# A change to a kernel

A Trainium2 kernel in Tile. Each change is traced through the code before it is run; then its result is given, and at the end why.

## The inputs

From the reference program:

~~~python
kernel_name = 'mk_flamingo_gated_d4_seqx_r4_e4d695'
~~~

The reference program's inputs, by name, type and shape:

~~~text
x: float32 [2, 1024, 256]
ctx_1024: float32 [2, 77, 256]
mask_1x1xSxS2_bk1: bool [1, 1, 1024, 77]
mask_SxS2_ik0: int32 [1024, 77]
g_xattn: float32 [4]
g_ffn: float32 [4]
L0_xattn_Wq: float32 [256, 256]
L0_xattn_bq: float32 [256]
L0_xattn_Wk: float32 [256, 256]
L0_xattn_bk: float32 [256]
L0_xattn_Wv: float32 [256, 256]
L0_xattn_bv: float32 [256]
L0_xattn_Wo: float32 [256, 256]
L0_xattn_bo: float32 [256]
L0_ffn_gate_w: float32 [8, 256]
L0_ffn_gate_b: float32 [8]
L0_ffn_w1: float32 [8, 256, 1024]
L0_ffn_b1: float32 [8, 1024]
L0_ffn_w3: float32 [8, 256, 1024]
L0_ffn_b3: float32 [8, 1024]
L0_ffn_w2: float32 [8, 512, 256]
L0_ffn_b2: float32 [8, 256]
L0_ffn_sw1: float32 [256, 1024]
L0_ffn_sb1: float32 [1024]
L0_ffn_sw3: float32 [256, 1024]
L0_ffn_sb3: float32 [1024]
L0_ffn_sw2: float32 [512, 256]
L0_ffn_sb2: float32 [256]
L1_xattn_Wq: float32 [256, 256]
L1_xattn_bq: float32 [256]
L1_xattn_Wk: float32 [256, 256]
L1_xattn_bk: float32 [256]
L1_xattn_Wv: float32 [256, 256]
L1_xattn_bv: float32 [256]
L1_ffn_Wg: float32 [256, 16]
L1_ffn_w1: float32 [16, 256, 1024]
L1_ffn_w2: float32 [16, 1024, 256]
L2_xattn_Wq: float32 [256, 256]
L2_xattn_bq: float32 [256]
L2_xattn_Wk: float32 [256, 256]
L2_xattn_bk: float32 [256]
L2_xattn_Wv: float32 [256, 256]
L2_xattn_bv: float32 [256]
L2_xattn_Wo: float32 [256, 256]
L2_xattn_bo: float32 [256]
L2_ffn_w1: float32 [1024, 256]
L2_ffn_b1: float32 [1024]
L2_ffn_w2: float32 [256, 1024]
L2_ffn_b2: float32 [256]
L3_xattn_Wq: float32 [256, 256]
L3_xattn_bq: float32 [256]
L3_xattn_Wk: float32 [256, 256]
L3_xattn_bk: float32 [256]
L3_xattn_Wv: float32 [256, 256]
L3_xattn_bv: float32 [256]
L3_xattn_Wo: float32 [256, 256]
L3_xattn_bo: float32 [256]
L3_ffn_gate_w: float32 [256, 8]
L3_ffn_gate_bias: float32 [8]
L3_ffn_w_gate: float32 [8, 256, 128]
L3_ffn_w_up: float32 [8, 256, 128]
L3_ffn_w_down: float32 [8, 128, 256]
L3_ffn_sw_gate: float32 [256, 256]
L3_ffn_sw_up: float32 [256, 256]
L3_ffn_sw_down: float32 [256, 256]
~~~

## The kernel

This version passes the check below. Parts that the changes do not touch are left out, as marked.

~~~python
from contextlib import ExitStack
import concourse.bass as bass
import concourse.tile as tile
from concourse import bass_isa, mybir
from concourse._compat import with_exitstack
from concourse.masks import make_identity
F32 = mybir.dt.float32
BF16 = mybir.dt.bfloat16
I32 = mybir.dt.int32
U8 = mybir.dt.uint8
AF = mybir.ActivationFunctionType
ALU = mybir.AluOpType
AX = mybir.AxisListType
PSUM = bass.MemoryType.PSUM
DRAM = bass.MemoryType.DRAM
P = 128
D = 256
NT = 2048
NTI = 16
NB = 4
TB = 512
NK = 77
NK1 = NK + 1
NH = 16
DH = 16
NST = 8
NEG = -3.0e38
MAGIC = 12582912.0
LN_EPS = 1e-5
Q_EPS = 1e-8
WBIG = 4096
# ... lines 32 to 37 stand in the diff
MATS = (("q", "k", "v", "o"), ("q", "k", "v"), ("q", "qs", "k", "ks", "v", "o"), ("q", "k", "v", "o"))
@with_exitstack
def flamingo_kernel(
    ctx, tc, x, ctxt, mask2, mask3, aw0, aw1, aw2, aw3, bcol, brow, rope, gatew, bcast,
    wbig0, b13, b2all, wbig1, wbig2, b1q, wbig3, out,
):
    nc = tc.nc
    V, S, G, T = nc.vector, nc.scalar, nc.gpsimd, nc.tensor
    const = ctx.enter_context(tc.tile_pool(name="const", bufs=1))
    xpool = ctx.enter_context(tc.tile_pool(name="xres", bufs=1))
    hpool = ctx.enter_context(tc.tile_pool(name="hT", bufs=1))
    wpool = ctx.enter_context(tc.tile_pool(name="wbig", bufs=3))
    apool = ctx.enter_context(tc.tile_pool(name="aw", bufs=1))
    lnp = ctx.enter_context(tc.tile_pool(name="ln", bufs=3))
    gp = ctx.enter_context(tc.tile_pool(name="gate", bufs=2))
    gs1 = ctx.enter_context(tc.tile_pool(name="gatestate", bufs=1))
    dram = ctx.enter_context(tc.tile_pool(name="dram", bufs=1, space=DRAM))
    psA = ctx.enter_context(tc.tile_pool(name="psA", bufs=4, space=PSUM))
    psB = ctx.enter_context(tc.tile_pool(name="psB", bufs=2, space=PSUM))
    def mm(name, dt=F32, cols=512):
        return psA.tile([P, cols], dt, tag="mm", name=name)
    def mm2(name):
        return psB.tile([P, 2, 512], F32, tag="mm2", name=name)
    xs = []
    def load_x(j):
        xb = xpool.tile([P, 4, D], F32, tag=f"x{j}", name=f"x{j}")
        nc.sync.dma_start(out=xb, in_=x[j * TB : (j + 1) * TB, :].rearrange("(k p) d -> p k d", p=P))
        xs.extend(xb[:, k, :] for k in range(4))
    load_x(0)
    ctx_sb = []
    for b in range(2):
        ct = const.tile([NK, D], F32, tag=f"ctx{b}", name=f"ctx{b}")
        nc.scalar.dma_start(out=ct, in_=ctxt[b * NK : (b + 1) * NK, :])
        ctx_sb.append(ct)
    aw_dram = (aw0, aw1, aw2, aw3)
    def load_attn(l):
        n = len(MATS[l])
        w = apool.tile([P, 6, 2, D], F32, tag="aw", name=f"aw{l}")
        nc.sync.dma_start(
            out=w[:, 0:n].rearrange("p n c e -> p (n c e)"), in_=aw_dram[l]
        )
        views = {m: w[:, k] for k, m in enumerate(MATS[l])}
        r = apool.tile([P, 2, D], F32, tag="arow", name=f"arow{l}")
        for k, m in enumerate("vo"):
            if f"{m}{l}" in ROW:
                at = ROW[f"{m}{l}"]
                nc.scalar.dma_start(
                    out=r[:, k], in_=brow.rearrange("o n -> (o n)")[at * D : (at + 1) * D].partition_broadcast(P)
# ... lines 86 to 94 left out
            w = wpool.tile([P, WBIG], F32, tag="wbig", name=f"wbig_{n}")
# ... lines 96 to 112 left out
    G.memset(ones, 1.0)
    nhalf = const.tile([P, NB], F32, tag="nhalf", name="nhalf")
    G.memset(nhalf, -0.5)
    headmask = const.tile([P, 8], F32, tag="headmask", name="headmask")
    G.affine_select(
# ... lines 118 to 120 left out
    G.affine_select(
# ... lines 122 to 136 left out
    G.memset(pick4[:, :, NK:NK1], 0.0)
    V.tensor_copy(pick4[:, :, 0:NK], hsel4.unsqueeze(2).to_broadcast([P, 4, NK]))
    ones2 = const.tile([NK1, 2, 2 * DH], F32, tag="ones2", name="ones2")
    G.memset(ones2, 0.0)
    last = const.tile([NK1, 1], F32, tag="last", name="last")
    G.memset(last, 1.0)
    G.affine_select(
        out=last, in_=last, compare_op=ALU.not_equal, fill=1e-30, base=-NK, pattern=[[0, 1]], channel_multiplier=1,
    )
    for i in range(2):
        V.tensor_copy(ones2[:, i, i * DH : (i + 1) * DH], last.to_broadcast([NK1, DH]))
# ... lines 148 to 156 left out
    def tables():
        nonlocal gw, b13_sb, b2_sb, b1q_sb, ones16, earlier, earlier16, pick, iota_c, tokid, tile128, rev
        nonlocal iota_p, iota_r, iota_t0, place3, within, iota_2p, tile256
# ... lines 160 to 169 left out
        G.memset(ones16, 1.0)
        earlier = const.tile([P, P], F32, tag="earlier", name="earlier")
        G.affine_select(
# ... lines 173 to 179 left out
        G.memset(pick[:, :, NK:NK1], 0.0)
        V.tensor_tensor(
            pick[:, :, 0:NK], hsel.unsqueeze(2).to_broadcast([P, NH, NK]),
            ident[:, 0:NK].unsqueeze(1).to_broadcast([P, NH, NK]), ALU.add,
        )
        def iota_f(name, shape, pattern, base, mult):
            ii = scratch.tile(shape, I32, tag=name + "_i", name=name + "_i")
            G.iota(ii, pattern=pattern, base=base, channel_multiplier=mult)
# ... lines 188 to 192 left out
        tile128 = iota_f("tile128", [P, NTI], [[P, NTI]], 0, 0)
        rev = iota_f("rev", [P, 16], [[-1, 16]], 16, 0)
        iota_p = iota_f("iota_p", [P, 1], [[0, 1]], 0, 1)
# ... lines 196 to 202 left out
        iota_t0 = pairs_of("iota_t0", NF0, NH0)
        place3 = iota_f("place3", [P, NQ0], [[P, NQ0]], 0, 1)
        within = const.tile([P, 16, NTI], F32, tag="within", name="within")
        G.memset(within, 1.0)
        G.memset(within[:, :, 0:1], 0.0)
        iota_2p = const.tile([P, 2], F32, tag="iota_2p", name="iota_2p")
        for k in range(2):
            V.tensor_scalar(iota_2p[:, k : k + 1], iota_p, 2.0, float(k), ALU.mult, ALU.add)
        tile256 = const.tile([P, NTI], F32, tag="tile256", name="tile256")
        V.tensor_scalar(tile256, tile128, 2.0, float(Y0), ALU.mult, ALU.add)
        for l, src, dt in ((2, mask2.bitcast(U8), U8), (3, mask3, I32)):
# ... lines 214 to 220 left out
            left = const.tile([P, NST], F32, tag=f"left{l}", name=f"left{l}")
            V.tensor_reduce(left, add, AX.X, ALU.min)
            V.tensor_scalar(left, left, -1.0, 1.0, ALU.mult, ALU.add)
            V.tensor_scalar(add, add, NEG, None, ALU.mult)
            mskp[l] = (add, left)
        scratch.release()
    gw = b13_sb = b2_sb = b1q_sb = ones16 = earlier = earlier16 = pick = iota_c = tokid = tile128 = rev = None
    iota_p = iota_r = iota_t0 = place3 = within = iota_2p = tile256 = None
    def layernorm(j, tagp, hT, each=None):
# ... lines 230 to 237 left out
        G.tensor_tensor(rs, ve, nhalf, ALU.pow)
        pts = [mm(f"hTp_{tagp}_{j}_{dc}") for dc in range(2)]
        for k in range(4):
# ... lines 241 to 244 left out
            if each is not None:
# ... lines 246 to 252 left out
    def bcl(ap, n):
        return ap.unsqueeze(2).to_broadcast([ap.shape[0], ap.shape[1], n])
    def bcm(ap, n):
        return ap.unsqueeze(1).to_broadcast([ap.shape[0], n, ap.shape[1]])
    def first_max(vals, n, oh, nm, pool=gp):
# ... lines 258 to 264 left out
        V.tensor_tensor(oh, s, bcl(m, n), ALU.is_equal)
    def two_max(vals, n, sel, nm, first=None, second=None, pool=gp):
        nb = vals.shape[1]
        a = pool.tile([P, nb, n], F32, tag=f"tm_a{nb}_{n}", name=f"tm_a_{nm}") if first is None else first
        first_max(vals, n, a, nm + "a", pool)
        rest = pool.tile([P, nb, n], F32, tag=f"tm_r{nb}_{n}", name=f"tm_r_{nm}")
        V.scalar_tensor_tensor(rest, a, NEG, vals, ALU.mult, ALU.add)
        oh = pool.tile([P, nb, n], F32, tag=f"tm_o{nb}_{n}", name=f"tm_o_{nm}") if second is None else second
        first_max(rest, n, oh, nm + "b", pool)
        V.tensor_tensor(sel, a, oh, ALU.add)
    def gate_logits(j, hT, off, n, nm, pl=None):
        pl = mm(f"lg_{nm}_{j}") if pl is None else pl
# ... lines 277 to 313 left out
    def heads_attention(l, ahead=None, behind=None):
        scale = 1.0 if l == 2 else 1.0 / 4.0
        with ExitStack() as st:
# ... lines 317 to 341 left out
            G.memset(kz[:, :, :, :, NK:NK1], 0.0)
# ... lines 343 to 347 left out
            for b in range(2):
# ... lines 349 to 356 left out
                G.memset(va, 0.0)
# ... lines 358 to 367 left out
            G.memset(madd, 0.0)
# ... lines 369 to 372 left out
                rp = wpool.tile([P, 2, NST * P], F32, tag="wbig", name="rope_sb")
# ... lines 374 to 378 left out
            def norm(j):
                if ahead is not None:
# ... lines 381 to 383 left out
                for k in range(4):
                    G.tensor_tensor(xs[4 * j + k], xs[4 * j + k], w["bo"], ALU.add)
# ... lines 386 to 497 left out
            def has(step, j, *rest):
                if 0 <= j < NB:
                    step(j, *rest)
# ... lines 501 to 511 left out
            for j in range(NB):
# ... lines 513 to 528 left out
                if behind is not None:
                    has(behind, j - 1)
            combine(NB - 1, 1)
            finish(NB - 1)
            if behind is not None:
                behind(NB - 1)
# ... lines 535 to 578 left out
            prs[j], dens[j] = pr, den
        def turned(j):
            pp = mm(f"pp{l}_{j}")
            for k in range(4):
                T.transpose(pp[:NK, k * P : (k + 1) * P], prs[j][:, k, :], ident)
            prs[j] = ap3.tile([NK, TB], F32, tag="pT", name=f"pT{l}_{j}", bufs=2)
            S.copy(prs[j], pp[:NK, :])
        def outputs(j):
            for k in range(4):
                i = 4 * j + k
                if k % 2 == 0:
                    po = mm(f"o{l}_{i}")
                half = po[:, (k % 2) * D : (k % 2 + 1) * D]
                T.matmul(half, lhsT=prs[j][:, k * P : (k + 1) * P], rhs=vs[j // 2], start=True, stop=True)
                V.scalar_tensor_tensor(xs[i], half, dens[j][:, k : k + 1], xs[i], ALU.mult, ALU.add)
        return norm, queries, scores, turned, outputs
    def route(nm, pool, pool2, oh, nf, nh, per, low, high):
        nti = oh[0].shape[1]
        n8i = 8 * nti
        def small(tag, shape, dt=F32):
            return pool.tile(shape, dt, tag=f"r_{tag}", name=f"r_{tag}_{nm}")
        sel = small("sel", [P, nti, 8])
        V.tensor_tensor(sel, oh[0], oh[1], ALU.add)
        sv = sel.rearrange("p i e -> p e i")
        pc = mm(f"r_cnt_{nm}")
        T.matmul(pc[:, 0:n8i], lhsT=earlier, rhs=sv, start=True, stop=True)
        pt = mm(f"r_tot_{nm}")
        T.matmul(pt[:, 0:n8i], lhsT=ones, rhs=sv, start=True, stop=True)
        tot = small("tot", [P, 8, nti])
        totf = tot.rearrange("p e i -> p (e i)")
        V.tensor_copy(totf, pt[:, 0:n8i])
        run = small("run", [P, 8, nti])
        V.tensor_tensor_scan(
            run.rearrange("p e i -> p (e i)"), within[:, 0:8].rearrange("p e i -> p (e i)"), totf, 0.0, ALU.mult, ALU.add
        )
        cmp = small("c8", [P, 8, 8])
        n8 = small("n8", [P, 8])
        both, pair, odd, uptop, uptoo = (small(t, [P, 8]) for t in ("both", "pair", "odd", "uptop", "uptoo"))
        V.tensor_tensor(cmp, bcl(run[:, :, nti - 1], 8), bcm(iota_r, 8), ALU.is_gt)
        V.tensor_reduce(both, cmp, AX.X, ALU.add)
        V.tensor_scalar(n8, run[:, :, nti - 1], float(P), None, ALU.subtract)
        V.tensor_tensor(cmp, bcl(n8, 8), bcm(iota_r, 8), ALU.is_gt)
        V.tensor_reduce(pair, cmp, AX.X, ALU.add)
        V.tensor_tensor(odd, both, pair, ALU.subtract)
        V.tensor_tensor_scan(uptop, ones[:, 0:8], pair, 0.0, ALU.mult, ALU.add)
        V.tensor_tensor_scan(uptoo, ones[:, 0:8], odd, 0.0, ALU.mult, ALU.add)
# ... lines 625 to 630 stand in the diff
        V.tensor_scalar(oddat, oddat, over, 2.0 * nf, ALU.add, ALU.add)
        V.scalar_tensor_tensor(oddat, oddat, float(P), ends, ALU.mult, ALU.subtract)
        V.tensor_tensor(diff, uptop, pair, ALU.subtract)
        V.scalar_tensor_tensor(diff, diff, 2.0 * P, oddat, ALU.mult, ALU.subtract)
        nt = nf + nh
        cx = small("cx", [P, nt, 8])
        te = small("te", [P, nt])
        V.tensor_tensor(cx, bcm(uptop, nt), bcl(iota_t0, 8), ALU.is_le)
        V.tensor_reduce(te, cx, AX.X, ALU.add)
        th, thc = small("th", [P, nh]), small("thc", [P, nh])
        V.tensor_scalar(th, iota_c[:, 0:nh], over, None, ALU.subtract)
        V.tensor_tensor(cx[:, 0:nh], bcm(uptoo, nh), bcl(th, 8), ALU.is_le)
        V.tensor_reduce(thc, cx[:, 0:nh], AX.X, ALU.add)
        V.tensor_scalar(th, te[:, nf:nt], 8.0, None, ALU.is_lt)
        V.tensor_tensor(te[:, nf:nt], te[:, nf:nt], th, ALU.mult)
        V.tensor_tensor(te[:, nf:nt], te[:, nf:nt], thc, ALU.add)
        V.tensor_scalar(te, te, 7.0, float(P), ALU.min, ALU.mult)
        wrow = small("wr", [P, nt], I32)
        V.tensor_scalar(wrow, te, iota_p, None, ALU.add)
        V.tensor_tensor(run, run, tot, ALU.subtract)
        V.tensor_tensor(run, run, pc[:, 0:n8i].rearrange("p (e i) -> p e i", i=nti), ALU.add)
        V.tensor_tensor(tot, run, bcl(ends, nti), ALU.is_lt)
        V.tensor_tensor(tot, tot, bcl(diff, nti), ALU.mult)
        V.tensor_tensor(run, run, tot, ALU.add)
        V.tensor_tensor(run, run, bcl(oddat, nti), ALU.add)
        rv = run.rearrange("p e i -> p i e")
        rowf = small("rf", [P, 2, nti])
        for k in range(2):
            V.tensor_tensor(sel, oh[k], rv, ALU.mult)
            V.tensor_reduce(rowf[:, k, :], sel, AX.X, ALU.add)
        rf = rowf.rearrange("p k i -> p (k i)")
        row = small("row", [P, 2 * nti], I32)
        V.tensor_copy(row, rf)
        nn = 2 * nti
        qq, rr = small("q", [P, nn]), small("r", [P, nn])
        V.tensor_scalar(qq, rf, 1.0 / P, 0.5 / P - 0.5, ALU.mult, ALU.add)
        V.tensor_scalar(qq, qq, MAGIC, None, ALU.add)
        V.tensor_scalar(qq, qq, MAGIC, None, ALU.subtract)
        V.scalar_tensor_tensor(rr, qq, -float(P), rf, ALU.mult, ALU.add)
        nq = 2 * nf + nh
        ps = mm(f"r_slot_{nm}")
        for n in range(0, nn, per):
            grp = slice(n, n + per)
            k, i = n // nti, n % nti
            a = pool2.tile([P, per, P], BF16, tag="r_a", name=f"r_a_{nm}_{n}")
            V.tensor_tensor(a, bcm(iota_c, per), bcl(rr[:, grp], P), ALU.is_equal)
            b = pool2.tile([P, 2, per, nq], BF16, tag="r_b", name=f"r_b_{nm}_{n}")
            V.tensor_tensor(b[:, 1], bcm(iota_c[:, 0:nq], per), bcl(qq[:, grp], nq), ALU.is_equal)
            V.tensor_scalar(b[:, 0], b[:, 1], low[:, k : k + 1], None, ALU.mult)
            V.tensor_tensor(b[:, 1], b[:, 1], bcl(high[:, i : i + per], nq), ALU.mult)
            for u in range(per):
                T.matmul(
                    ps[:, 0 : 2 * nq], lhsT=a[:, u, :], rhs=b[:, :, u, :],
                    start=(n + u == 0), stop=(n + u == nn - 1),
# ... lines 685 to 691 stand in the diff
    h1_dram = dram.tile([NT, D], F32, tag="h_dram", name="h_dram")
    eo1_dram = dram.tile([NE * C, D], F32, tag="eo_dram", name="eo_dram")
    oh1 = gs1.tile([P, NTI, NE], BF16, tag="oh1", name="oh1")
    place1 = gs1.tile([P, NTI, 2, NE], BF16, tag="place1", name="place1")
    wgt1 = gs1.tile([P, NTI], F32, tag="wgt1", name="wgt1")
    row1 = gs1.tile([P, NTI], I32, tag="row1", name="row1")
    hT1 = {}
    def gate1_norm(j):
        def keep(i, h):
            nc.sync.dma_start(out=h1_dram[i * P : (i + 1) * P, :], in_=h)
        hT1[j] = new_hT(j, "f1")
        layernorm(j, "f1", hT1[j], each=keep)
    def gate1(j):
        pl = gate_logits(j, hT1[j], 8, NE, "f1")
        lg = gp.tile([P, NB, NE], F32, tag="g1l", name=f"g1l_{j}")
        V.tensor_copy(lg, pl)
        blk = slice(4 * j, 4 * j + 4)
        first_max(lg, NE, oh1[:, blk, :], f"f1_{j}")
        V.tensor_scalar(place1[:, blk, 0, :], oh1[:, blk, :], iota_p, None, ALU.mult)
        V.tensor_tensor(place1[:, blk, 1, :], oh1[:, blk, :], bcl(tile128[:, blk], NE), ALU.mult)
        m = gp.tile([P, NB], F32, tag="g1m", name=f"g1m_{j}")
        V.tensor_reduce(m, lg, AX.X, ALU.max)
        V.tensor_tensor(lg, lg, bcl(m, NE), ALU.subtract)
        S.activation(lg, lg, AF.Exp)
        V.tensor_reduce(m, lg, AX.X, ALU.add)
        V.reciprocal(wgt1[:, blk], m)
    wsh = {}
    def shared_first(n):
        wsh[n] = wpool.tile([P, 4096], F32, tag="wbig", name=f"w0s_{n}")
        nc.sync.dma_start(
            out=wsh[n], in_=wbig0[8 * P * 4096 : 9 * P * 4096].rearrange("(r f) -> r f", f=4096)
        )
    def ffn0(st1):
        h_dram = dram.tile([NT, D], F32, tag="h0_dram", name="h0_dram")
        eo_dram = dram.tile([NQ0 * P, D], F32, tag="eo0_dram", name="eo0_dram")
        with ExitStack() as st:
            f1 = st.enter_context(tc.tile_pool(name="f0a", bufs=1))
            f2 = st.enter_context(tc.tile_pool(name="f0b", bufs=2))
            f3 = st.enter_context(tc.tile_pool(name="f0c", bufs=3))
            n13 = 9 * P * 4096
            w13rows = wbig0[0:n13].rearrange("(r f) -> r f", f=4096)
            rest0 = n13 // W2
            w2rows = wbig0.rearrange("(r f) -> r f", f=W2)
            def shared_rest(n):
                w = f3.tile([P, W2], F32, tag="w02", name=f"w02s_{n}")
                nc.scalar.dma_start(out=w, in_=w2rows[rest0 + 8 * P : rest0 + 9 * P])
                wsh[n] = wsh[n], w
            shared_rest(0)
            hTs = []
            oh = [f1.tile([P, NTI, 8], F32, tag=f"oh{k}", name=f"oh0_{k}") for k in range(2)]
# ... lines 742 to 744 left out
            for j in range(NB):
                hT = new_hT(j, "f0")
                layernorm(j, "f0", hT, each=keep)
                hTs.append(hT)
                blk = slice(4 * j, 4 * j + 4)
                lg = gate_logits(j, hT, 0, 8, "f0")
# ... lines 751 to 761 left out
                two_max(bi, 8, sel, f"f0_{j}", oh[0][:, blk, :], oh[1][:, blk, :])
# ... lines 763 to 766 left out
                for k in range(2):
                    wt = gp.tile([P, NB, 8], F32, tag="g0w", name=f"g0w_{j}_{k}")
                    V.tensor_tensor(wt, comb[:, :, 0:8], oh[k][:, blk, :], ALU.mult)
                    V.tensor_reduce(wk[:, k, blk], wt, AX.X, ALU.add)
                for k in range(4):
                    pc = mm(f"cT_{j}_{k}")
                    T.transpose(pc[:9, 0:P], comb[:, k, :], ident)
                    cT = f2.tile([9, P], F32, tag="cT", name=f"cTs_{j}_{k}")
                    S.copy(cT, pc[:9, 0:P])
                    pb = mm(f"cb_{j}_{k}")
                    T.matmul(pb[:, 0:D], lhsT=cT, rhs=b2_sb, start=True, stop=True)
                    V.tensor_tensor(xs[4 * j + k], xs[4 * j + k], pb[:, 0:D], ALU.add)
            def views(w13, w2):
                return (
                    w13.rearrange("p (c w a i) -> p c w a i", c=2, w=2, a=2),
                    w2[:, 0:1024].rearrange("p (i d) -> p i d", i=4),
                    w2[:, 1024:1040].rearrange("p (w a i) -> p w a i", w=2, a=2),
                )
            def hidden(w13, bias, rhs, n, hid, nm):
                per = TB // n
                for ic in range(4):
                    if ic % per == 0:
                        g = f2.tile([P, per, n], F32, tag="ug", name=f"ug{nm}_{ic}")
                        li = f2.tile([P, per, n], F32, tag="ul", name=f"ul{nm}_{ic}")
                    if per > 1:
                        pa = mm2(f"h{nm}_{ic}")
                        both = [pa[:, a, 0 : 2 * n].rearrange("p (w t) -> p w t", w=2) for a in range(2)]
                    else:
                        both = [mm2(f"h{nm}_{ic}_{a}") for a in range(2)]
                    for a, u in enumerate((g, li)):
                        for wi in range(2):
                            for dc in range(2):
                                T.matmul(
                                    both[a][:, wi, :], lhsT=w13[:, dc, wi, a, ic * P : (ic + 1) * P], rhs=rhs(dc),
                                    start=(dc == 0), stop=(dc == 1),
                                )
                        uu = u[:, ic % per, :]
                        S.activation(uu, both[a][:, 0, :], AF.Identity, bias=bias[:, 0, a, ic : ic + 1])
                        V.scalar_tensor_tensor(
                            uu, both[a][:, 1, :], bias[:, 1, a, ic : ic + 1], uu, ALU.add, ALU.mult
                        )
                    if ic % per == per - 1:
                        part = hid[:, ic - per + 1 : ic + 1, :]
                        V.tensor_scalar(g, g, 7.0, None, ALU.min)
                        S.activation(part, g, AF.Sigmoid, scale=1.702)
                        V.tensor_scalar(li, li, -7.0, 7.0, ALU.max, ALU.min)
                        V.tensor_tensor(g, g, part, ALU.mult)
                        V.scalar_tensor_tensor(part, li, 1.0, g, ALU.add, ALU.mult)
# ... lines 815 to 821 stand in the diff
                def fetch(out, src, at):
                    G.indirect_dma_start(
                        out=out, out_offset=None, in_=src, in_offset=bass.IndirectOffsetOnAxis(ap=at, axis=0),
                    )
                xg = []
                for s, q in enumerate(pieces(t)):
                    x1 = f3.tile([P, D], F32, tag="xg0", name=f"xg0_{t}_{s}", bufs=4)
                    fetch(x1, h_dram, slot[:, q : q + 1])
                    xg.append(x1)
                w13 = wpool.tile([P, 4096], F32, tag="wbig", name=f"w0_{t}")
                fetch(w13, w13rows, wrow[:, t : t + 1])
                w2 = f3.tile([P, W2], F32, tag="w02", name=f"w02_{t}")
                fetch(w2, w2rows, wrow2[:, t : t + 1])
                loaded[t] = views(w13, w2), xg
            def turn(t):
                xgT = f2.tile([P, 2, 2 * P], F32, tag="xgT0", name=f"xgT0s_{t}")
                n = len(pieces(t)) * P
                px = mm(f"xgT0_{t}")
                pxv = px.rearrange("p (c t) -> p c t", c=2)
                for s in range(n // P):
                    for dc in range(2):
                        T.transpose(
                            pxv[:, dc, s * P : (s + 1) * P], loaded[t][1][s][:, dc * P : (dc + 1) * P], ident
                        )
                V.tensor_copy(xgT[:, :, 0:n], pxv[:, :, 0:n])
                turned[t] = xgT
            def shared(j):
                w13, w2, bias = views(*wsh[j // 2])
                hid = f2.tile([P, 4, TB], F32, tag="hid", name=f"hid_s_{j}")
                def rest():
                    for k in range(4):
                        i = 4 * j + k
                        po = mm(f"eo_s_{i}")
                        for ic in range(4):
                            T.matmul(
                                po[:, 0:D], lhsT=hid[:, ic, k * P : (k + 1) * P], rhs=w2[:, ic, :],
                                start=(ic == 0), stop=(ic == 3),
                            )
                        V.scalar_tensor_tensor(xs[i], po[:, 0:D], tg[:, 4:5], xs[i], ALU.mult, ALU.add)
                return hidden(w13, bias, lambda dc: hTs[j][:, dc, :], TB, hid, f"s_{j}"), rest
            def routed(t):
                (w13, w2, bias), _ = loaded[t]
                n = len(pieces(t)) * P
                hid = f2.tile([P, 4, 2 * P], F32, tag="hidr", name=f"hid_r_{t}")[:, :, 0:n]
                def rest():
                    po = mm(f"eo0_{t}")
                    eo = f2.tile([P, 2, D], F32, tag="eo0", name=f"eo0s_{t}")
                    for s, q in enumerate(pieces(t)):
                        for ic in range(4):
                            T.matmul(
                                po[:, s * D : (s + 1) * D], lhsT=hid[:, ic, s * P : (s + 1) * P], rhs=w2[:, ic, :],
                                start=(ic == 0), stop=(ic == 3),
                            )
                    S.copy(eo[:, 0 : n // P].rearrange("p s d -> p (s d)"), po[:, 0 : n // P * D])
                    q = pieces(t)[0]
                    nc.sync.dma_start(
# ... lines 878 to 908 stand in the diff
                        ga = lnp.tile([P, D], F32, tag="h", name=f"ga0_{i}_{k}", bufs=4)
                        G.indirect_dma_start(
                            out=ga, out_offset=None, in_=eo_dram,
                            in_offset=bass.IndirectOffsetOnAxis(ap=row[:, k * NTI + i : k * NTI + i + 1], axis=0),
                        )
                        V.scalar_tensor_tensor(xs[i], ga, wk[:, k, i : i + 1], xs[i], ALU.mult, ALU.add)
# ... lines 915 to 920 stand in the diff
            norm, queries, scores, turned1, outputs = whole_attention(1, st1)
            next(s2)
            gathered(2)
            next(s2)
            norm(0)
            gathered(3)
            next(s2)
            queries(0)
            norm(1)
            s3, rest3 = shared(3)
            next(s3)
            rest2()
            scores(0)
            queries(1)
            next(s3)
            turned1(0)
            scores(1)
            norm(2)
            next(s3)
            outputs(0)
            queries(2)
            turned1(1)
            next(s3)
            gate1_norm(0)
            scores(2)
            outputs(1)
            rest3()
        gate1(0)
        norm(3)
        turned1(2)
        gate1_norm(1)
        queries(3)
        outputs(2)
        gate1(1)
        scores(3)
        gate1_norm(2)
        turned1(3)
        gate1(2)
        outputs(3)
        gate1_norm(3)
        gate1(3)
    def combine1(j):
        for i in range(4 * j, 4 * j + 4):
            ga = lnp.tile([P, D], F32, tag="h", name=f"ga_{i}", bufs=4)
            G.indirect_dma_start(
# ... lines 966 to 969 left out
    def ffn1(meanwhile):
        with ExitStack() as st:
            f1 = st.enter_context(tc.tile_pool(name="f1a", bufs=1))
            f2 = st.enter_context(tc.tile_pool(name="f1c", bufs=2))
            f3 = st.enter_context(tc.tile_pool(name="f1b", bufs=3))
# ... lines 975 to 995 left out
            at = f1.tile([P, NTI, C], BF16, tag="atc", name="atc")
            pslot = mm("slot")
            for q in range(4):
                part = slice(4 * q, 4 * q + 4)
                V.tensor_tensor(at[:, part], bcm(iota_c, 4), bcl(loc[:, part], C), ALU.is_equal)
                for i in range(4 * q, 4 * q + 4):
                    T.matmul(
                        pslot[:, 0 : 2 * NE], lhsT=at[:, i, :], rhs=place1[:, i].rearrange("p s e -> p (s e)"),
                        start=(i == 0), stop=(i == NTI - 1),
                    )
            slotf = f1.tile([P, NE], F32, tag="slotf", name="slotf")
            V.tensor_reduce(slotf, pslot[:, 0 : 2 * NE].rearrange("p (s e) -> p e s", s=2), AX.X, ALU.add)
            slot = f1.tile([P, NE], I32, tag="slot", name="slot")
            V.tensor_copy(slot, slotf)
            xgs, xgTs, hs = {}, {}, {}
            def fetch(e):
                xgs[e] = f3.tile([P, D], F32, tag="xg", name=f"xg_{e}", bufs=4)
                G.indirect_dma_start(
# ... lines 1014 to 1016 left out
            def turn(e):
                pt = mm(f"xgT_{e}")
                for dc in range(2):
                    T.transpose(pt[:, dc * P : (dc + 1) * P], xgs[e][:, dc * P : (dc + 1) * P], ident)
                xgTs[e] = f3.tile([P, 2, C], F32, tag="xgT", name=f"xgTs_{e}")
                V.tensor_copy(xgTs[e].rearrange("p c t -> p (c t)"), pt[:, 0 : 2 * C])
            def first(e):
# ... lines 1024 to 1032 left out
                hs[e] = f2.tile([P, 2, 512], F32, tag="hh", name=f"hh_{e}")
                S.activation(hs[e][:, 0, :], ph[:, 0, :], AF.Relu)
                V.tensor_scalar(hs[e][:, 1, :], ph[:, 1, :], 0.0, None, ALU.max)
            def second(e):
# ... lines 1037 to 1043 left out
                eo = f3.tile([P, D], F32, tag="eo", name=f"eos_{e}")
# ... lines 1045 to 1057 left out
            turn(0)
            for e in range(NE):
# ... lines 1060 to 1062 left out
                if e + 1 < NE:
                    turn(e + 1)
# ... lines 1065 to 1071 left out
    def quant2():
# ... lines 1073 to 1107 left out
        q2["row"] = s2row
        q2["max"] = w2p.tile([P, NTI], F32, tag="rmax", name="rmax")
        tmp.release()
    def norm2(j):
# ... lines 1112 to 1122 left out
        G.tensor_tensor(rs, ve, nhalf, ALU.pow)
# ... lines 1124 to 1128 left out
    def ffn2(meanwhile):
        with ExitStack() as st:
            f1 = st.enter_context(tc.tile_pool(name="f2a", bufs=1))
            f2 = st.enter_context(tc.tile_pool(name="f2b", bufs=2))
            w1q, w2q = q2["w1"], q2["w2"]
            def quant_scale(mx, nm):
                al = f1.tile([P, 1], F32, tag=f"al{nm}", name=f"al{nm}")
                G.partition_all_reduce(al, mx, P, bass_isa.ReduceOp.max)
# ... lines 1137 to 1144 left out
            V.reciprocal(b2, q2["row"])
            G.tensor_tensor(b2, b2, bc[:, 24 : 24 + D], ALU.mult)
            V.tensor_scalar(q2["row"], q2["row"], tg[:, 6:7], None, ALU.mult)
            hTs = []
            for j in range(NB):
                hT = new_hT(j, "f2")
# ... lines 1151 to 1159 left out
            for p in range(2):
                xq = f1.tile([P, 2, 2, TB], BF16, tag=f"xq{p}", name=f"xq_{p}")
                for u in range(2):
                    t = f2.tile([P, 2, TB], F32, tag="t", name=f"xt_{p}_{u}")
# ... lines 1164 to 1181 left out
                            else wpool.tile([P, 4, 2 * TB], F32, tag="wbig", name=f"h2_{p}_{fc // 4}")
# ... lines 1183 to 1197 left out
            def integers(n):
                p, at = n // 4, n % 4 * 2 * P
                hq = f2.tile([P, 8, 2 * P], BF16, tag="q", name=f"hq_{n}")
                for g in range(2):
                    t = f2.tile([P, 4, 2 * P], F32, tag="t", name=f"ht_{n}_{g}")
                    V.tensor_scalar(t, hs[p, g][:, :, at : at + 2 * P], inv2, MAGIC, ALU.mult, ALU.add)
# ... lines 1204 to 1206 left out
            G.memset(less, -MAGIC)
            hqs = {0: integers(0)}
            sc2 = f1.tile([P, D], F32, tag="sc2", name="sc2")
            V.tensor_scalar(sc2, q2["row"], s_h, None, ALU.mult)
# ... lines 1211 to 1213 left out
            for i in range(NTI):
                G.tensor_tensor(xs[i], xs[i], bq2, ALU.add)
            for n in range(NTI // 2):
# ... lines 1217 to 1226 left out
                y = f2.tile([P, 2, D], F32, tag="y", name=f"y2_{n}")
# ... lines 1228 to 1235 left out
    def norm3(j):
        if not rows3:
            rows3.append(wpool.tile([P, NTI, D], F32, tag="wbig", name="h3"))
            rows3.append(wpool.tile([P, WBIG], F32, tag="wbig", name="w3sh"))
# ... lines 1240 to 1252 left out
        G.tensor_tensor(rs, ve, nhalf, ALU.pow)
# ... lines 1254 to 1260 left out
    def ffn3():
        h3, wsh = rows3
        nt = NF0 + NH0
        order = mixed(NF0, NH0)
        w3rows = wbig3[0:8].rearrange("e p f -> (e p) f")
        with ExitStack() as st:
            f1 = st.enter_context(tc.tile_pool(name="f3a", bufs=1))
            f2 = st.enter_context(tc.tile_pool(name="f3b", bufs=2))
            f3 = st.enter_context(tc.tile_pool(name="f3c", bufs=3))
            fx = st.enter_context(tc.tile_pool(name="f3d", bufs=8))
            hTs = {}
            def turned(j):
                hT = new_hT(j, "f3")
# ... lines 1274 to 1287 left out
            def gate():
                lgs = f3.tile([P, TB], F32, tag="sg", name="lgs3", bufs=4)
# ... lines 1290 to 1305 left out
                V.tensor_tensor(
                    tm.rearrange("p k (g e) -> p k g e", e=2), sf.rearrange("p k (g e) -> p k g e", e=2),
                    gsel.unsqueeze(3).to_broadcast([P, NTI, 4, 2]), ALU.mult,
                )
                sel = f1.tile([P, NTI, 8], F32, tag="g3sel", name="g3sel")
                oh = [f1.tile([P, NTI, 8], F32, tag=f"oh{k}", name=f"oh3_{k}") for k in range(2)]
                two_max(tm, 8, sel, "f3", oh[0], oh[1], pool=f1)
                return sf, sel, oh
            def weigh(sf, sel, oh):
# ... lines 1315 to 1322 left out
                for k in range(2):
                    wt = f1.tile([P, NTI, 8], F32, tag="g3w", name=f"g3w_{k}")
                    V.tensor_tensor(wt, sel, oh[k], ALU.mult)
                    V.tensor_reduce(wk[:, k], wt, AX.X, ALU.add)
                return wk
            def pieces(t):
                return range(2 * t, 2 * t + 2) if t < NF0 else range(NF0 + t, NF0 + t + 1)
# ... lines 1330 to 1333 left out
            def activated(pa, n, nm):
                sg = f3.tile([P, TB], F32, tag="sg", name=f"sg3_{nm}", bufs=4)[:, 0:n]
# ... lines 1336 to 1345 left out
            def shared(j):
                both = [views(wsh[:, u * W3 : (u + 1) * W3]) for u in range(2)]
                sgs = [hidden(w, lambda dc: hTs[j][:, dc, :], TB, f"s{j}_{u}") for u, (w, _) in enumerate(both)]
                def rest():
# ... lines 1350 to 1358 left out
                return rest
            loaded, xTs = {}, {}
            def fetch(out, src, at):
                G.indirect_dma_start(
                    out=out, out_offset=None, in_=src, in_offset=bass.IndirectOffsetOnAxis(ap=at, axis=0),
                )
            def load(t):
                xg = []
                for q in pieces(t):
                    x1 = fx.tile([P, D], F32, tag="xg", name=f"xg3_{q}", bufs=12)
                    fetch(x1, h3_dram, slot[:, q : q + 1])
                    xg.append(x1)
                w = fx.tile([P, W3], F32, tag="w3", name=f"w3_{t}")
                at = nc.sync.value_load(wrow[0:1, t : t + 1])
                nc.sync.dma_start(out=w, in_=w3rows[bass.ds(at, P), :])
                loaded[t] = views(w), xg
            def turn(t):
                n = len(pieces(t)) * P
                xT = f3.tile([P, 2, 2 * P], F32, tag="xT", name=f"xT3s_{t}")
                px = mm(f"xT3_{t}")
                pxv = px.rearrange("p (c t) -> p c t", c=2)
                for s in range(n // P):
                    for dc in range(2):
                        T.transpose(
                            pxv[:, dc, s * P : (s + 1) * P], loaded[t][1][s][:, dc * P : (dc + 1) * P], ident
                        )
                S.copy(xT[:, :, 0:n], pxv[:, :, 0:n])
                xTs[t] = xT
            def routed(t):
                (w, wd), _ = loaded[t]
                n = len(pieces(t)) * P
                sg = hidden(w, lambda dc: xTs[t][:, dc, 0:n], n, f"r{t}")
                def rest():
                    po = mm(f"eo3_{t}")
                    for s in range(n // P):
                        T.matmul(
                            po[:, s * D : (s + 1) * D], lhsT=sg[:, s * P : (s + 1) * P], rhs=wd, start=True, stop=True
                        )
                    eo = f3.tile([P, 2, D], F32, tag="eo", name=f"eo3s_{t}", bufs=4)
                    S.copy(eo[:, 0 : n // P].rearrange("p s d -> p (s d)"), po[:, 0 : n // P * D])
                    for s, q in enumerate(pieces(t)):
                        put = G.indirect_dma_start(
                            out=y3_dram, out_offset=bass.IndirectOffsetOnAxis(ap=dest[:, q : q + 1], axis=0),
                            in_=eo[:, s, :], in_offset=None,
                        )
                        tc.declare_no_dep(put.ins, group="y3", reason="rows of their own")
                        tc.add_to_no_dep_group("y3", put.ins)
                return rest
            pl = mm("lg_f3")
# ... lines 1408 to 1414 stand in the diff
            slot = f1.tile([P, NQ0], I32, tag="slot", name="slot3")
            V.tensor_scalar(tok, tok, MAGIC, None, ALU.add)
            V.tensor_scalar(slot, tok, MAGIC, None, ALU.subtract)
            free = f1.tile([P, NQ0], F32, tag="free", name="free3")
            V.tensor_scalar(free, slotf, 0.0, None, ALU.is_equal)
            V.tensor_tensor(free, free, place3, ALU.mult)
            dest = f1.tile([P, NQ0], I32, tag="dest", name="dest3")
            V.tensor_tensor(dest, slotf, free, ALU.add)
            AHEAD = 5
            late = []
            def push(rest):
                late.append(rest)
                if len(late) > 1:
                    late.pop(0)()
            for t in order[0:AHEAD]:
                load(t)
            wk = weigh(*picked)
            for j in range(3):
                push(shared(j))
            turn(order[0])
            for n, t in enumerate(order):
                push(routed(t))
                if n + 1 < nt:
                    turn(order[n + 1])
                if n + AHEAD < nt:
                    load(order[n + AHEAD])
            push(shared(3))
            late.pop(0)()
            for j in range(NB):
                y = f2.tile([P, 4, 2, D], F32, tag="y", name=f"y3_{j}")
                nc.sync.dma_start(
                    out=y.rearrange("p i k d -> p i (k d)"),
                    in_=y3_dram[Y0 + 2 * TB * j : Y0 + 2 * TB * (j + 1), :].rearrange("(i p k) d -> p i (k d)", p=P, k=2),
                )
                for k4 in range(4):
                    i = 4 * j + k4
                    for k in range(2):
                        V.scalar_tensor_tensor(xs[i], y[:, k4, k], wk[:, k, i : i + 1], xs[i], ALU.mult, ALU.add)
    def whole(steps):
        for _ in steps:
            pass
    whole(heads_attention(0, ahead=lambda j: tables() if j == 2 else shared_first(0) if j == 3 else None))
    attn_w[1] = load_attn(1)
    with ExitStack() as st1:
        ffn0(st1)
    q2["pool"] = tc.alloc_tile_pool(name="w2p", bufs=1, side="right")
# ... lines 1461 to 1467 left out
    attn3 = heads_attention(3, behind=norm3)
# ... lines 1469 to 1475 left out
def _layout(inputs):
# ... lines 1477 to 1529 left out
    rest = np.zeros((9, P, W2), w2.dtype)
    rest[:, :, 0:1024] = w2.reshape(9, 4, P, D).transpose(0, 2, 1, 3).reshape(9, P, -1)
    rest[:, :, 1024:1040] = out["b13"].reshape(P, 9, -1).transpose(1, 0, 2)
    out["wbig0"] = np.concatenate([w13.reshape(-1), rest.reshape(-1)])
# ... lines 1534 to 1549 left out
    def units(w, shared):
        u = np.concatenate([w, shared.reshape(D, 2, P).transpose(1, 0, 2)])
# ... lines 1552 to 1581 left out
~~~

## The check

Each version is built for the chip and then run in the instruction-level simulator with its race detector on. The run must end, and the outputs must be finite and agree with the reference within bounds. A version can fail by a data race, a semaphore race, a deadlock, NaN or inf, wrong values, a read of memory that it has not written, or a refusal by the build. The simulator fills memory that was never written with NaN and refuses most reads of bytes that still belong to an earlier tile. Tile gives a tile its slot at its first write; tiles of one tag take their slots in the order in which the code first writes them, while other ready work may be reordered; a deadlock over slots is found when the kernel is built. The race detector takes semaphore waits and drains, with what follows from them, as order. Queue order serves between TensorE's matmuls and transposes, except in the row-tile case below; on another engine it does not order a compute instruction's write after an earlier compute instruction's read, whatever the distance. It also counts as data races, when nothing orders them, two engines on one PSUM bank and 32-partition quadrant, reads included; two matmuls from different row tiles of one tiling mode into one bank and quadrant; and two Pool instructions in which different Q7 cores both read or both write the same 16 partitions, the cores being counted from each operand's start partition. A wait on an engine's compute instruction covers its earlier compute instructions. Most reads of SBUF or PSUM bytes last written under another tensor's name are refused, padding included.

## Change 1, to the kernel above

~~~diff
--- before.py
+++ after.py
@@ -32,6 +32,7 @@
 W3 = 768
 W2 = 1152
 NQ0, NF0, NH0 = 39, 15, 9
+NO0 = 5
 Y0 = 5120
 COL = {"q0": 0, "k0": 1, "q1": 2, "k1": 3, "q2": 4, "qs2": 5, "k2": 6, "ks2": 7, "q3": 8, "k3": 9}
 ROW = {"v0": 0, "o0": 1, "v1": 2, "v2": 3, "o2": 4, "v3": 5, "o3": 6}
@@ -625,6 +626,8 @@
         over = small("over", [P, 1])
         V.tensor_scalar(over, uptop[:, 7:8], 2.0, -2.0 * nf, ALU.mult, ALU.add)
         V.tensor_scalar(over, over, 0.0, None, ALU.max)
+        ones_used = small("used", [P, 1], I32)
+        V.tensor_tensor(ones_used, uptoo[:, 7:8], over, ALU.add)
         ends, oddat, diff = (small(t, [P, 8]) for t in ("ends", "oddat", "diff"))
         V.tensor_scalar(ends, pair, 2.0 * P, None, ALU.mult)
         V.tensor_tensor(oddat, uptoo, odd, ALU.subtract)
@@ -685,7 +688,7 @@
                 )
         slotf = small("slotf", [P, nq])
         V.tensor_reduce(slotf, ps[:, 0 : 2 * nq].rearrange("p (s q) -> p q s", s=2), AX.X, ALU.add)
-        return row, slotf, wrow
+        return row, slotf, wrow, ones_used
     def mixed(nf, nh):
         return sorted(range(nf + nh), key=lambda t: ((t + 0.5) / nf, 0) if t < nf else ((t - nf + 0.5) / nh, 1))
     NE, C, NF = 16, 128, 8
@@ -815,7 +818,7 @@
                     yield
             loaded, turned = {}, {}
             nt = NF0 + NH0
-            order = mixed(NF0, NH0)
+            order = mixed(NF0, NO0)
             def pieces(t):
                 return range(2 * t, 2 * t + 2) if t < NF0 else range(NF0 + t, NF0 + t + 1)
             def load(t):
@@ -878,31 +881,38 @@
                         out=eo_dram[q * P : q * P + n, :].rearrange("(s p) d -> p s d", p=P), in_=eo[:, 0 : n // P]
                     )
                 return hidden(w13, bias, lambda dc: turned[t][:, dc, 0:n], n, hid, f"r_{t}"), rest
-            row, slotf, wrow = route("f0", f1, f2, oh, NF0, NH0, 2, iota_p.to_broadcast([P, 2]), tile128)
+            row, slotf, wrow, used0 = route("f0", f1, f2, oh, NF0, NH0, 2, iota_p.to_broadcast([P, 2]), tile128)
             slot = f1.tile([P, NQ0], I32, tag="slot", name="slot0")
             V.tensor_copy(slot, slotf)
             wrow2 = f1.tile([P, nt], I32, tag="wrow2", name="wrow2")
             V.tensor_scalar(wrow2, wrow, rest0, None, ALU.add)
-            jobs = [(shared, 0), (shared, 1)] + [(routed, t) for t in order]
-            left = None
-            for n, (job, arg) in enumerate(jobs):
-                if n == 0:
-                    load(order[0])
-                    load(order[1])
-                steps, rest = job(arg)
-                for ic, _ in enumerate(steps):
-                    if ic == 0 and left is not None:
-                        left()
-                    if ic == 1 and n + 1 < len(jobs) and jobs[n + 1][0] is routed:
-                        turn(jobs[n + 1][1])
-                left = rest
-                if job is routed:
-                    at = order.index(arg) + 2
-                    if at < nt:
-                        load(order[at])
-                    elif at == nt:
-                        shared_first(1)
-                        shared_rest(1)
+            def chain(jobs, order, behind=None):
+                left = None
+                for n, (job, arg) in enumerate(jobs):
+                    if n == 0:
+                        for t in order[:2]:
+                            load(t)
+                        if job is routed:
+                            turn(arg)
+                    steps, rest = job(arg)
+                    for ic, _ in enumerate(steps):
+                        if ic == 0 and left is not None:
+                            left()
+                        if ic == 1 and n + 1 < len(jobs) and jobs[n + 1][0] is routed:
+                            turn(jobs[n + 1][1])
+                    left = rest
+                    if job is routed:
+                        at = order.index(arg) + 2
+                        if at < len(order):
+                            load(order[at])
+                        elif at == len(order) and behind is not None:
+                            behind()
+                return left
+            def second_load():
+                shared_first(1)
+                shared_rest(1)
+            count = nc.values_load(used0[0:1, 0:1], min_val=0, max_val=NH0)
+            left = chain([(shared, 0), (shared, 1)] + [(routed, t) for t in order], order, second_load)
             def gathered(j):
                 for i in range(4 * j, 4 * j + 4):
                     for k in range(2):
@@ -915,6 +925,9 @@
             s2, rest2 = shared(2)
             next(s2)
             left()
+            rare = range(NF0 + NO0, nt)
+            with tc.If(count > NO0):
+                chain([(routed, t) for t in rare[:3]], rare[:3])()
             prefetch(1)
             gathered(0)
             gathered(1)
@@ -1408,7 +1421,7 @@
             for j in range(NB):
                 turned(j)
             picked = gate()
-            row, slotf, wrow = route("f3", f1, f2, picked[2], NF0, NH0, 4, iota_2p, tile256)
+            row, slotf, wrow, _ = route("f3", f1, f2, picked[2], NF0, NH0, 4, iota_2p, tile256)
             tok = f1.tile([P, NQ0], F32, tag="tok", name="tok3")
             V.tensor_scalar(tok, slotf, -float(Y0), 0.0, ALU.add, ALU.max)
             V.tensor_scalar(tok, tok, 0.5, -0.25, ALU.mult, ALU.add)
~~~

### Trace

1. Hunks in order.
   - Adds the constant `NO0 = 5`.
   - `route` gains `ones_used`, an I32 `[P, 1]` tile with tag `r_used`, computed on VectorE.
   - `route` returns four values.
   - The ffn0 `order` becomes `mixed(15, 5)`, that is tiles 0..19 instead of 0..23.
   - The job loop becomes `chain`. `second_load` wraps the shared refill, and `count` is read by `nc.values_load`.
   - After `left()`, a `tc.If(count > NO0)` runs `chain` over `rare[:3]`. The tags involved are `wbig`, `w02`, `xg0`, `xgT0`, `ug`, `ul`, `hidr`, `eo0`, `mm` and `mm2`, and `eo_dram` is written.
   - ffn3 unpacks four values.

2. `ones_used`. `uptoo[:, 7:8]` is the last column of the scan over `odd`, and `over` has just been clamped at 0. Both are F32 `[P, 1]` in SBUF and are written before this line. The output is I32 and the sums are small integers, so conversion is exact. `dest` in ffn3 is already produced by a `tensor_tensor` from F32 to I32. All partitions hold the same number because the totals come from a matmul with `ones`, so `[0:1, 0:1]` represents them. Both callers of `route` unpack four values; in ffn3 the tile is simply unread.

3. Does `used` count the half tiles in their order? Half slot h belongs to pair overflow when h < over. After that, `th = iota_c - over` selects the odd tiles: `uptoo <= th` picks the expert. `oddat` adds `over` and `2.0 * nf`, so odd rows start directly after the overflow. Halves 0..used-1 are therefore contiguous, and tile 15 + h is needed exactly when h < used. With used at most 5, tiles 15..19 suffice, which matches `count > NO0`.

4. Size of `used`. There are 4096 routed rows, 32 pieces of 128, plus the waste of eight experts, which sums to an integer from 0 to 7 pieces. With at least 15 pairs, pieces = 30 + used. A typical waste of 4 gives used = 6, so the conditional is probably taken. The extreme waste of 7 gives 9, equal to `NH0`, so the `max_val` bound holds. With fewer than 15 pairs `over` is 0 and used is at most 8.

5. `rare = range(20, 24)`, and `rare[:3]` is 20, 21, 22. Is tile 23 missed? It is needed only when used = 9, meaning the eight partly filled last pieces together waste seven full pieces, so they hold only 128 rows among them. In that case `gathered` would read `eo_dram` rows from piece 38 that nobody wrote. For gate counts from drawn inputs this is a far tail; for used up to 8, pieces 35..37 are covered. The drawn routing is not printed, so this remains a data-dependent hole rather than a certain failure.

6. Unwritten rows of `eo_dram`. When the block is skipped, pieces 35..38 stay unwritten. `gathered` fetches only rows named in `row`, and each names a real slot below piece 30 + used. The AP passed is the whole `eo_dram`, but the indirect offsets choose the rows touched. No unwritten row is consumed for used up to 8.

7. `chain`, first call. n=0: loads order[0] and order[1]; the job is `shared`, so no turn. n=1: at ic 0 `left()` is shared 0's rest; at ic 1 it turns order[0]. n=2: routed order[0]; after it, index 0 + 2 = 2 loads order[2]. A middle trip at index 10 loads index 12. At index 18, at = 20 equals `len(order)`, so `second_load` fills `wbig` and `w02` for shared 2 and 3. At index 19, at = 21 does nothing. The last rest is returned and called after `next(s2)`. This is the old sequence at a shorter length.

8. `chain` inside the conditional. n=0: loads 20 and 21, then `turn(20)`, since no earlier job does it. routed(20): at ic 1 turn(21). Then at = 2 < 3, so load(22). n=1: at ic 0 rest of 20, at ic 1 turn(22); at = 3 equals the length and `behind` is None. n=2: rest of 21. The trailing `()` runs the rest of 22. `range` supports `.index` and slicing. Every `loaded[t]` and `turned[t]` exists before use.

9. Could slots lock up in the block? `wbig` has 3 bufs: `w0s_1` stays live for shared 2 and 3, leaving two for `w0_20` and `w0_21`. `w0_22` needs `w0_20`, whose last readers are routed(20)'s matmuls, already traced. `w02` has 3 bufs: `w02s_1` is held, 20 and 21 fill the rest, and `w02_22` needs `w02_20`, whose last reader is rest of 20, traced after load(22). Does rest of 20 depend on that fetch? It uses TensorE, ScalarE and a sync-queue DMA, nothing on the Pool queue, so it may be scheduled first. Both sit inside the same block, so the discrete unit does not cut the release off.

10. Remaining tags. `xg0` has 4 bufs and each rare tile uses one. `xgT0`, `ug`, `ul`, `hidr` and `eo0` rotate by two with readers inside the block. shared(2) is paused after ic 0, so its `mm2` and `ug`/`ul` values are already consumed; `hid` is another tag. `prefetch(1)` stays behind the block and takes `wbig` afterwards.

11. Order over the block. `eo_dram` is written there by `nc.sync.dma_start` and read by `G.indirect_dma_start` in `gathered`, without any no-dependency declaration, so Tile tracks the pair as before. `used0` is written by VectorE and read by the value load, another tracked tile access, and its pool outlives the block. The Trainium skill does not say how a conditional's semaphores are balanced; no printed line adds a manual one.

12. Space: one 4-byte column per partition before padding in each of two pools, growth too small to sum.

13. Weighing. The only fault found is tile 23 when used = 9, an unlikely draw. The riskiest new access is the gather from `eo_dram` rows written only conditionally; it is closed by `count > NO0` together with the contiguous half order set by `th = iota_c - over`. A pass is the forecast, with residual doubt over the conditional's handling and that draw.

Verdict before the run: it passes the check (chance of passing: 75 in 100).

### Result

The version deadlocked.

~~~text
DeadlockException: Deadlock detected!
Tile arow2_5354 (needed by I-5355, InstDMACopy from kernel.py::85) is waiting for a slot of tag 'arow' of pool 'aw' (bufs=1); all of that tag's slots are held by arow1_1196.
Tile aw2_5352 (needed by I-5353, InstDMACopy from kernel.py::77) is waiting for a slot of tag 'aw' of pool 'aw' (bufs=1); all of that tag's slots are held by aw1_1194.
Tile w0_20_4108 (needed by I-4103, BassTileConditionalBlock from kernel.py::929) is waiting for a slot of tag 'wbig' of pool 'wbig' (bufs=3); only 1 of that tag's slots is held (by w0s_1_3990), but this control-flow block can't start until as many are free as its body uses.
If the tiles on a line above must be live at the same time, raise bufs= for their tag or give some of them another tag.
  line 1591, in kernel: with tile.TileContext(nc) as tc:
~~~

## Trying a fix

The message's third line is the root: the block at `tc.If` cannot start because only `w0s_1` holds one of the three `wbig` slots, yet the body needs more than the two left. `chain` over `rare[:3]` writes `w0_20`, `w0_21` and `w0_22`: three slots, plus one held until shared 2 and 3 finish after the block. Step 9 counted on reuse inside the body; the block asks for its slots beforehand. The `aw` and `arow` lines wait for attention 1, traced behind the block. The change's `with tc.If` over three tiles set this off. `w02` has the same count, `w02s_1` plus three in three, though the message omits it. A repair must keep each body to two weight tiles. One block per half tile does so for both tags without more space, and covers tile 23, which `rare[:3]` drops.

~~~diff
--- before.py
+++ after.py
@@ -927,6 +927,7 @@
             left()
             rare = range(NF0 + NO0, nt)
-            with tc.If(count > NO0):
-                chain([(routed, t) for t in rare[:3]], rare[:3])()
+            for t in rare:
+                with tc.If(count > t - NF0):
+                    chain([(routed, t)], [t])()
             prefetch(1)
             gathered(0)
~~~

Each body now takes one `wbig` and one `w02` slot beside `w0s_1` and `w02s_1`, so two of three are in use. A tile 15 + h of `rare` runs exactly when `count` exceeds h, so every half tile that is needed writes its rows, 23 included. No tile grows. The new risk is four conditionals in a row on one loaded count; registers, skipped writes and ordering over the branches were hidden by the first failure. A pass is more likely than not. Chance of passing: 72 in 100.

The patched version passed the check.

The run confirms that the build no longer deadlocks and the check passes; the patched version was not run on a chip. The patch cures the fault for the check. It gives up the loads and turns made ahead between half tiles. "A repair must keep each body to two weight tiles" is too strong: a fourth slot in both `wbig` and `w02`, if space allows, is another place. No run shows whether tile 23 was needed.

## Why change 1 failed

The message supplies the rule: a control-flow block starts only when as many slots of a tag are free as its body uses. Reuse inside the body does not lower that number here. Before the change no conditional stood in this code: each load in the job loop waited only for its own slot, and the release of an earlier tile could come between two loads. Inside the block that release comes too late, since the block has not started, and the shared jobs that would free the remaining slot are traced after it.

On a chip. The build stops while the instructions are being ordered, so no program exists and nothing reaches a chip.

The trace in hindsight. Step 9 went wrong. It rightly left two slots beside `w0s_1`, then concluded "the discrete unit does not cut the release off". It took the rotation of slots inside the body to be enough, as in straight-line code, without asking what the block needs before it starts. Its reasoning about `w02` has the same gap.

Step 13 therefore named the wrong place as the riskiest. Steps 5 and 13 raised tile 23, missed by `rare[:3]` when `used` is 9. That hole was real in the code, though the failing build never got as far as running; the patched version does not have it, since its loop takes every tile of `rare`.

To carry over. When loads are moved into a Tile conditional block, add the slots its body uses per tag (at most `bufs`) to those held by other tiles, which the body does not use and whose last readers come after the block, and compare the sum with `bufs`. Do not count on slots being reused within the body to let the block start.
